# A change to a kernel

A Trainium2 kernel in raw Bass. Each change is traced through the code before it is run; then its result is given, and at the end why.

## The inputs

From the reference program:

~~~python
kernel_name = 'mk_adaln_d1_jaxref_r8_ed7e6e'
~~~

The reference program's inputs, by name, type and shape:

~~~text
L0_attn_x: float32 [16, 512, 128]
L0_attn_norm_g: float32 [128]
L0_attn_norm_b: float32 [128]
L0_attn_f_Win: float32 [512, 128]
L0_attn_f_convw: float32 [256, 1, 4]
L0_attn_f_convb: float32 [256]
L0_attn_f_Wx: float32 [40, 256]
L0_attn_f_Wdt: float32 [256, 8]
L0_attn_f_bdt: float32 [256]
L0_attn_f_Alog: float32 [256, 16]
L0_attn_f_D: float32 [256]
L0_attn_f_Wout: float32 [128, 256]
L0_attn_b_Win: float32 [512, 128]
L0_attn_b_convw: float32 [256, 1, 4]
L0_attn_b_convb: float32 [256]
L0_attn_b_Wx: float32 [40, 256]
L0_attn_b_Wdt: float32 [256, 8]
L0_attn_b_bdt: float32 [256]
L0_attn_b_Alog: float32 [256, 16]
L0_attn_b_D: float32 [256]
L0_attn_b_Wout: float32 [128, 256]
L0_ffn_gate_w: float32 [128, 8]
L0_ffn_ew1: float32 [8, 128, 256]
L0_ffn_ew2: float32 [8, 128, 256]
L0_ffn_ew3: float32 [8, 256, 128]
L0_ffn_sw1: float32 [128, 256]
L0_ffn_sw2: float32 [128, 256]
L0_ffn_sw3: float32 [256, 128]
L0_c: float32 [16, 128]
L0_wmod: float32 [128, 768]
~~~

## The kernel

This version passes the check below. Parts that the changes do not touch are left out, as marked.

~~~python
import concourse.bass as bass
from concourse import mybir
from contextlib import ExitStack
NB, T, D = 16, 512, 128
P = 128
NT = T // P
E = 2 * D
NH = E // P
N = 16
R = 8
TAPS = 4
NX = 8
NE = NX + 1
HID = 2 * D
EPS = 1e-5
STEPS = 2 * N
PAD = TAPS - 1
KINDS = 6
U, Z, XD, DT, CP = 0, 2, 4, 5, 7
PREP = 8
PIECES = 1 + 2 * PREP + NH
POSTB, PROJ, H2T, GATE, DOWN = 0, 2, 3, 4, 5
PREP_SLOT = (19, 0)
U_AT, Z_AT, XD_AT, DT_AT, LN1P_AT, CP_AT, V_AT = 0, 4, 6, 7, 9, 9, 11
LN_SLOT, XN_SLOT = 9, 16
POST_F_SLOT = 17
POSTB_SLOT, PROJ_SLOT, FX_SLOT, LN3_SLOT, H2T_SLOT, GATE_SLOT = 1, 3, 5, 6, 9, 10
UP_SLOT, DOWN_SLOT = 10, 13
def piece(d, kind, half=0):
    return 1 + PREP * d + kind + half
def xn_piece(b):
    return 0 if isinstance(b, int) and b == 0 else PIECES * b - NH
def post_piece(b, half):
    no_xn = 1 if isinstance(b, int) and b == NB - 1 else 0
    return PIECES * b + PIECES - 1 + half - no_xn
def up_at(slot):
    k = slot - UP_SLOT
    return k if 0 <= k < 2 * NE else None
def down_at(slot):
    e, odd = divmod(slot - DOWN_SLOT, 2)
    return e if 0 <= e < NE and not odd else None
ORDER = [NX] + list(range(NX))
def adaln_mamba_moe(nc, t, out):
    f32, u32 = mybir.dt.float32, mybir.dt.uint32
    ALU, ACT = mybir.AluOpType, mybir.ActivationFunctionType
    ctx = ExitStack()
    with ctx:
        def sb(name, shape, dt=f32):
            return ctx.enter_context(nc.sbuf_tensor(name, shape, dt))
        def ps(name, shape):
            return ctx.enter_context(nc.psum_tensor(name, shape, f32))
        def sem(name):
            return ctx.enter_context(nc.semaphore(name))
        ident = sb("ident", [P, P])
        iota8 = sb("iota8", [P, NX])
# ... lines 56 to 58 left out
        bdt = [sb(f"bdt{d}", [P, NH]) for d in range(2)]
# ... lines 60 to 79 left out
        modF = sb("modF", [P, 2, D])
        modC = sb("modC", [D, 2])
        x = sb("x", [P, NT, D])
        st = sb("st", [P, NT, 6])
        stat = sb("stat", [P, NT, 6])
        mhalf = sb("mhalf", [P, NT])
        rstd = sb("rstd", [P, NT])
        z1 = sb("z1", [P, NT, D])
        xn = sb("xn", [P, NT, D])
        xnT = sb("xnT", [D, T + 2 * PAD])
        h1K = sb("h1K", [P, NT, D])
        xR = sb("xR", [P, NT, D])
        diag = sb("diag", [P, 2, NH, P])
# ... lines 93 to 97 left out
        cc = [sb(f"cc{d}", [P, NT, N]) for d in range(2)]
        xb = sb("xb", [P, NH, T])
        ab = sb("ab", [P, NH, T])
        dt_ = [sb(f"dt{d}", [P, NH, T]) for d in range(2)]
# ... lines 102 to 107 left out
        def part(buf, rows, lo, shape):
            flat = buf.rearrange("p a b c -> p (a b c)") if len(buf.shape) == 4 else buf.rearrange("p a b -> p (a b)")
            size = 1
            for k in shape:
                size *= k
            flat = flat[0:rows, lo:lo + size]
            if len(shape) == 1:
                return flat
            if len(shape) == 2:
                return flat.rearrange("p (a b) -> p a b", b=shape[1])
            return flat.rearrange("p (a b c) -> p a b c", b=shape[1], c=shape[2])
# ... lines 119 to 126 left out
        x2 = sb("x2", [P, NT, D])
        stF = sb("stF", [P, NT, 6])
        statF = sb("statF", [P, NT, 6])
        rstdF = sb("rstdF", [P, NT])
# ... lines 131 to 136 left out
        topf = sb("topf", [P, NT, 2])
# ... lines 138 to 140 left out
        gw = sb("gw", [P, 2, NT])
        hot = sb("hot", [P, 2, NT, NX])
        hotw = sb("hotw", [P, 2, NT, NX])
        wts = sb("wts", [P, NT, NX])
# ... lines 145 to 153 left out
        psP = ps("psP", [P, T])
# ... lines 155 to 157 left out
        b_dram = nc.dram_tensor("b_rows", (2, N, T), f32, kind="Internal").ap()
        mod_dram = nc.dram_tensor("mod_table", (NB, KINDS * D), f32, kind="Internal").ap()
        loaded = sem("loaded")
        diag_ok = sem("diag_ok")
        const_ok = sem("const_ok")
# ... lines 163 to 174 left out
        lnA = sem("lnA")
        rstdA = sem("rstdA")
        zA = sem("zA")
# ... lines 178 to 180 left out
        pP_free = sem("pP_free")
        th_s = sem("th_s")
        silu_s = sem("silu_s")
        sp_s = sem("sp_s")
        dt_s = sem("dt_s")
# ... lines 186 to 197 left out
        lnF = sem("lnF")
        rstdF_s = sem("rstdF_s")
        zF_s = sem("zF_s")
        gate_s = sem("gate_s")
# ... lines 202 to 204 left out
        F0_free = sem("F0_free")
        F1_free = sem("F1_free")
        pf_s = sem("pf_s")
        act_s = sem("act_s")
        facc_s = sem("facc_s")
        gw_s = sem("gw_s")
        o_s = sem("o_s")
        out_d = sem("out_d")
        GATES = 13
        GATE_D = 6
        LOADS = 16 * 29
        MOD_STEPS = 12
        CONSTS = 5
        block = ctx.enter_context(nc.Block())
        def wait(eng, s, value):
            if not (isinstance(value, int) and value <= 0):
                eng.wait_ge(s, value)
        def passes(eng, body):
            body(0, True, False, False)
            body(1, True, True, False)
            with eng.Fori(2, NB - 1) as b:
                body(b, True, True, False)
            body(NB - 1, True, True, True)
            body(NB, False, True, True)
        @block.sync
        def _(sp):
            small = nc.allow_non_contiguous_dma(reason="small weight columns")
            with small:
                for d in range(2):
# ... lines 234 to 245 left out
                    ):
                        sp.dma_start(dst, src).then_inc(loaded, 16)
                for dst, src in (
                    (c_nat[:, :], t["c"]),
# ... lines 250 to 262 left out
            def load(b):
                wait(sp, h1_s, 2 * b)
                sp.dma_start(x[:, :, :], t["x"][bass.ds(b, 1)].rearrange("a (k p) d -> p (a k) d", p=P))\
                    .then_inc(x_in, 16)
                row = mod_dram[bass.ds(b, 1), 0:2 * D].broadcast_to([P, 2 * D])
                sp.dma_start(modA[:, :, :].rearrange("p k d -> p (k d)"), row).then_inc(modA_in, 16)
            def rows_out(b, d):
                sp.wait_ge(pP_free, PIECES * b + piece(d, XD) + 1)
                sp.dma_start(b_dram[d], xd[R:R + N, :]).then_inc(brow_out, 16)
            def rows_in(b, d, pair):
                used = 2 * (N * b + N * d // 2 + pair - 1)
                if pair == 0:
                    sp.wait_ge(brow_out, 16 * (2 * b + d + 1))
                wait(sp, bt_s, used)
                src = b_dram[d, 2 * pair:2 * pair + 2, :].rearrange("n t -> (n t)").unsqueeze(0)
                sp.dma_start(bb[:, pair % 2, :, :].rearrange("p n t -> p (n t)"), src.broadcast_to([P, 2 * T]))\
                    .then_inc(bb_in[pair % 2], 16)
# ... lines 280 to 283 left out
            def body(b, scan, ffn, last):
                for slot in range(STEPS):
                    if scan and slot == PREP_SLOT[1] + XD_AT + 1:
                        rows_out(b, 1)
                    if scan and not last and slot == PREP_SLOT[0] + XD_AT + 1:
                        rows_out(b + 1, 0)
                    if slot % 2 == 0:
                        step = slot + 4
                        if scan and step < STEPS:
                            rows_in(b, step // N, step % N // 2)
                        elif scan and not last:
                            rows_in(b + 1, 0, (step - STEPS) // 2)
                    if slot == 0:
                        early(b, scan, ffn, last)
                    if slot == 0 and not (isinstance(b, int) and b < 2):
                        store(b - 2)
# ... lines 300 to 313 left out
            def store(fb):
                sp.wait_ge(o_s, 2 * fb + 2)
                sp.dma_start(out[bass.ds(fb, 1)].rearrange("a (k p) d -> p (a k) d", p=P), osb[:, :, :])\
                    .then_inc(out_d, 16)
# ... lines 318 to 321 left out
        def _(pool):
            g = nc.gpsimd
            g.memset(ident[:, :], 0.0).then_inc(ident_ok, 1)
            pool.wait_ge(ident_ok, 1)
            g.affine_select(out=ident[:, :], in_=ident[:, :], compare_op=ALU.not_equal, fill=1.0, base=0,
                            pattern=[[-1, P]], channel_multiplier=1).then_inc(ident_ok, 1)
            g.iota(iota8[:, :], pattern=[[1, NX]], base=0, channel_multiplier=0,
                   allow_small_or_imprecise_dtypes=True).then_inc(const_ok, 1)
            g.memset(mhalf[:, :], -0.5).then_inc(const_ok, 1)
            def over_tiles(row):
                return row.unsqueeze(1).broadcast_to([P, NT, D])
            def bmul(step, d, n):
                wait(pool, h_s, step - 1)
                if n == 0:
                    pool.wait_ge(v_s, bmul.unit)
                if n % 2 == 0:
                    pool.wait_ge(bb_in[n // 2 % 2], 64 * bmul.unit + 16 * (n // 4) - 48)
                g.tensor_tensor(bt[:, n % 2, :, :], v[d][:, :, :],
                                bb[:, n // 2 % 2, n % 2, :].unsqueeze(1).broadcast_to([P, NH, T]),
                                ALU.mult).then_inc(bt_s, 1)
            def rsqrt(dst, src):
                return g.tensor_tensor(dst, src, mhalf[:, :], ALU.pow)
            def norms(b, slot):
                if slot == LN_SLOT + 1:
                    if isinstance(b, int) and b == 0:
                        pool.wait_ge(const_ok, CONSTS)
                    pool.wait_ge(lnA, 20 * b + 10)
                    rsqrt(rstd[:, :], stat[:, :, 3]).then_inc(rstdA, 1)
                if slot == LN_SLOT + 3:
                    pool.wait_ge(zA, 8 * b + 4)
                    pool.wait_ge(modA_in, 16 * b + 16)
                    wait(pool, pP_full, xn_piece(b - 1) + 1)
                    g.tensor_tensor(xn[:, :, :], z1[:, :, :], over_tiles(modA[:, 1, :]), ALU.mult).then_inc(h1_s, 1)
                    pool.wait_ge(h1_s, 2 * b + 1)
                    g.tensor_tensor(z1[:, :, :], xn[:, :, :], over_tiles(modA[:, 0, :]), ALU.add).then_inc(h1_s, 1)
                if slot == LN_SLOT + 5:
                    pool.wait_ge(lnA, 20 * b + 20)
                    rsqrt(rstd[:, :], stat[:, :, 3]).then_inc(rstdA, 1)
            def make_v(b, d):
                pool.wait_ge(dt_s, 2 * b + d + 1)
                wait(pool, bt_s, STEPS * (b - 1) + N * (d + 1))
                g.tensor_tensor(v[d][:, :, :], u[d][:, :, :], dt_[d][:, :, :], ALU.mult).then_inc(v_s, 1)
            def output(fb):
                pool.wait_ge(facc_s, NX * NT * fb + NX * NT)
                g.tensor_tensor(fx[:, :, :], facc[:, :, :], over_tiles(modF[:, 1, :]), ALU.mult).then_inc(o_s, 1)
                pool.wait_ge(o_s, 2 * fb + 1)
                wait(pool, out_d, 16 * fb)
                g.tensor_tensor(osb[:, :, :], fx[:, :, :], x2[:, :, :], ALU.add).then_inc(o_s, 1)
            def ffn_side(fb, slot):
                if slot == FX_SLOT:
                    pool.wait_ge(F2_free, (DOWN + 1) * fb + PROJ + 1)
                    pool.wait_ge(modF_in, 48 * fb + 48)
                    wait(pool, o_s, 2 * fb)
                    g.tensor_tensor(x2[:, :, :], fx[:, :, :], over_tiles(modF[:, 0, :]), ALU.mult).then_inc(x2_s, 1)
                    pool.wait_ge(x2_s, 2 * fb + 1)
                    pool.wait_ge(xR_in, 16 * fb + 16)
                    g.tensor_tensor(x2[:, :, :], x2[:, :, :], xR[:, :, :], ALU.add).then_inc(x2_s, 1)
                if slot == LN3_SLOT:
                    pool.wait_ge(lnF, 10 * fb + 10)
                    rsqrt(rstdF[:, :], statF[:, :, 3]).then_inc(rstdF_s, 1)
                k = up_at(slot - 1)
                if k is not None:
                    at = 2 * NE * fb + k
                    pool.wait_ge(pf_s, at + 1)
                    pool.wait_ge(F1_free, at + 1)
                    wait(pool, F2_full, (DOWN + NE) * fb + DOWN + k // 2 - 1 if k >= 4 else (DOWN + NE) * fb)
                    g.tensor_tensor(act[:, k // 2 % 2, k % 2, :], pf[:, k % 2, :], gf[:, k % 3, :], ALU.mult)\
                        .then_inc(act_s, 1)
            def side(b, slot, prep_b, prep_f, post_f):
                if prep_f is not None:
                    norms(prep_f, slot)
                    if slot == PREP_SLOT[0] + V_AT:
                        make_v(prep_f, 0)
                if prep_b and slot == PREP_SLOT[1] + V_AT:
                    make_v(b, 1)
            for slot in range(STEPS):
                side(-1, slot, False, 0, False)
            bmul.unit = 1
            bmul(0, 0, 0)
            def body(b, scan, ffn, last):
                for slot in range(STEPS):
                    if scan:
                        nxt = slot + 1
                        if nxt < STEPS:
                            bmul.unit = 2 * b + 1 + nxt // N
                            bmul(STEPS * b + nxt, nxt // N, nxt % N)
                        elif not last:
                            bmul.unit = 2 * b + 3
                            bmul(STEPS * b + nxt, 0, 0)
                    if slot == 0 and not (isinstance(b, int) and b < 2):
                        output(b - 2)
                    if scan:
                        side(b, slot, True, None if last else b + 1, True)
                    if ffn:
                        ffn_side(b - 1, slot)
# ... lines 417 to 419 left out
        def _(act_e):
            s = nc.scalar
            act_e.wait_ge(loaded, LOADS)
            s.activation(c_th[:, :], c_nat[:, :], ACT.Tanh, scale=0.5).then_inc(c_step, 1)
            for d in range(2):
                s.activation(aneg[d][:, :, :], alog[d][:, :, :], ACT.Exp).then_inc(halved, 1)
            act_e.wait_ge(halved, 2)
            for d in range(2):
                s.activation(aneg[d][:, :, :], aneg[d][:, :, :], ACT.Copy, scale=-1.0).then_inc(halved, 1)
# ... lines 429 to 441 left out
            def exps(step, b, d, n):
                wait(act_e, h_s, step)
                lo, hi, first = (1, T, 0) if d == 0 else (0, T - 1, T - 1)
                decay = psA[:, :].rearrange("p (k t) -> p k t", t=T)
                if n == 0:
                    act_e.wait_ge(dt_s, 2 * b + d + 1)
                    s.activation(decay[:, :, first:first + 1], zero[:, :, :], ACT.Copy).then_inc(a_s, 1)
                for half in range(NH):
                    s.activation(decay[:, half, lo:hi], dt_[d][:, half, lo:hi], ACT.Exp,
                                 scale=aneg[d][:, half, n:n + 1]).then_inc(a_s, 1)
            def take(b, pos):
                act_e.wait_ge(pP_full, PIECES * b + pos + 1)
            def silu(b, d, kind, half):
                k = 8 * b + 4 * d + kind + half
                at = kind + half
                take(b, piece(d, kind, half))
                wait(act_e, silu_s, k - 3)
                if kind == U:
                    s.activation(xh[:, at, :], psP[:, :], ACT.Identity, scale=0.5,
                                 bias=convb[d][:, half:half + 1]).then_inc(pP_free, 1)
                else:
                    s.activation(xh[:, at, :], psP[:, :], ACT.Copy, scale=0.5).then_inc(pP_free, 1)
                act_e.wait_ge(pP_free, PIECES * b + piece(d, kind, half) + 1)
                s.activation(th[:, at, :], xh[:, at, :], ACT.Tanh).then_inc(th_s, 1)
            def prep(b, d, k):
                if k - U_AT in (1, 3):
                    silu(b, d, U, (k - U_AT) // 2)
                if k == XD_AT:
                    take(b, piece(d, XD))
                    wait(act_e, brow_out, 16 * (2 * b + d))
                    s.activation(xd[:, :], psP[0:R + N, :], ACT.Copy).then_inc(pP_free, 1)
                if k == CP_AT:
                    take(b, piece(d, CP))
                    s.activation(cc[d][:, :, :], psP[:, 0:NT * N], ACT.Copy).then_inc(pP_free, 1)
                if k - DT_AT in (0, 1):
                    half = k - DT_AT
                    q = 5 * (2 * b + d)
                    take(b, piece(d, DT, half))
                    wait(act_e, dt_s, 2 * b + d)
                    s.activation(xb[:, half, :], psP[:, :], ACT.Identity,
                                 bias=bdt[d][:, half:half + 1]).then_inc(pP_free, 1)
                    act_e.wait_ge(pP_free, PIECES * b + piece(d, DT, half) + 1)
                    s.activation(ab[:, half, :], xb[:, half, :], ACT.Abs).then_inc(sp_s, 1)
                    act_e.wait_ge(sp_s, q + 2 * half + 1)
                    s.activation(ab[:, half, :], ab[:, half, :], ACT.Exp, scale=-1.0).then_inc(sp_s, 1)
                if k - Z_AT in (0, 1):
                    silu(b, d, Z, k - Z_AT)
            def ln1p(b, d):
                act_e.wait_ge(sp_s, 5 * (2 * b + d) + 4)
                s.activation(ab[:, :, :], ab[:, :, :], ACT.Ln, bias=1.0).then_inc(sp_s, 1)
            def side(b, slot, prep_b, prep_f):
                if prep_f is not None:
                    if slot == XN_SLOT:
                        act_e.wait_ge(pP_full, xn_piece(prep_f) + 1)
                        s.activation(xnT[:, PAD:PAD + T], psP[:, :], ACT.Identity, scale=norm[:, 0:1],
                                     bias=norm[:, 1:2]).then_inc(pP_free, 1)
                    prep(prep_f, 0, slot - PREP_SLOT[0])
                if prep_b:
                    prep(b, 1, slot - PREP_SLOT[1])
            def ffn_side(fb, slot):
                if slot == H2T_SLOT:
                    act_e.wait_ge(F2_full, (DOWN + NE) * fb + H2T + 1)
                    act_e.wait_ge(modF_in, 48 * fb + 48)
                    s.activation(h2T[:, :], F2[:, :], ACT.Identity, scale=modC[:, 1:2], bias=modC[:, 0:1])\
                        .then_inc(F2_free, 1)
                if slot == GATE_SLOT + 2:
                    act_e.wait_ge(gate_s, GATES * fb + GATE_D)
                    s.activation(ge[:, :], gd[:, :], ACT.Exp).then_inc(ge_s, 1)
                k = up_at(slot)
                if k is not None:
                    at = 2 * NE * fb + k
                    act_e.wait_ge(F0_full, at + 1)
                    wait(act_e, pf_s, at - 1)
                    s.activation(tf[:, k % 2, :], F0[:, :], ACT.Tanh, scale=0.5).then_inc(F0_free, 1)
                    s.activation(hf[:, k % 2, :], F0[:, :], ACT.Copy).then_inc(F0_free, 1)
                    act_e.wait_ge(F1_full, at + 1)
                    wait(act_e, act_s, at - 2)
                    s.activation(gf[:, k % 3, :], F1[:, :], ACT.Copy).then_inc(F1_free, 1)
                if down_at(slot) == 0:
                    act_e.wait_ge(F2_full, (DOWN + NE) * fb + DOWN + 1)
                    wait(act_e, o_s, 2 * fb)
                    s.activation(facc[:, :, :], F2[:, :], ACT.Copy).then_inc(F2_free, 1)
# ... lines 524 to 529 left out
            def body(b, scan, ffn, last):
                for slot in range(STEPS):
                    nxt = slot + 1
                    if scan and nxt < STEPS:
                        exps(STEPS * b + nxt, b, nxt // N, nxt % N)
                    elif scan and not last:
                        exps(STEPS * b + nxt, b + 1, 0, 0)
                    if scan and not last and slot == PREP_SLOT[0] + LN1P_AT:
                        ln1p(b + 1, 0)
                    if scan and slot == PREP_SLOT[1] + LN1P_AT:
                        ln1p(b, 1)
                    if scan:
                        if slot == FX_SLOT + 2:
                            wait(act_e, F2_free, (DOWN + 1) * (b - 1) + PROJ + 1)
                            act_e.wait_ge(h1_s, 2 * b + 2)
                            s.activation(h1K[:, :, :], z1[:, :, :], ACT.Copy).then_inc(h1K_s, 1)
                    if ffn:
                        ffn_side(b - 1, slot)
                    if scan:
                        side(b, slot, True, None if last else b + 1)
            passes(act_e, body)
        @block.vector
        def _(dve):
# ... lines 553 to 578 left out
            dve.wait_ge(mod_v, KINDS + 2)
            w.tensor_scalar(gabs[:, :, :], gabs[:, :, :], 0.25, None, ALU.max).then_inc(mod_v, 1)
            w.tensor_scalar(gsgn[:, :, :], gsgn[:, :, :], -1.0, None, ALU.add).then_inc(mod_v, 1)
            dve.wait_ge(mod_v, KINDS + 4)
            for k in range(2):
                w.tensor_tensor(mod[:, 2 + 3 * k, :], gsgn[:, k, :], gabs[:, k, :], ALU.mult).then_inc(mod_v, 1)
            dve.wait_ge(mod_v, MOD_STEPS)
            def scan(step, d, n, unit):
                dve.wait_ge(a_s, NH * (step + 1) + unit)
                dve.wait_ge(bt_s, step + 1)
                wait(dve, pH_full, 2 * step - 2)
                order = slice(None) if d == 0 else slice(None, None, -1)
                w.tensor_tensor_scan(h[:, n % 2, :, :].rearrange("p k t -> p (k t)")[:, order], psA[:, order],
                                     bt[:, n % 2, :, :].rearrange("p k t -> p (k t)")[:, order],
                                     0.0, ALU.mult, ALU.add).then_inc(h_s, 1)
            def read_out(step, d, n, b):
                wait(dve, acc_s, NT * step)
# ... lines 596 to 600 left out
                for i in range(NT):
                    if i % 2 == 0:
                        dve.wait_ge(pH_full, 2 * step + 1 + i // 2)
                    dst, src = acc[d][:, i, :], psH[:, i * E:i * E + E]
                    c = cc[d][:, i, n:n + 1]
                    if n == 0:
                        w.tensor_scalar(dst, src, c, None, ALU.mult).then_inc(acc_s, 1)
                    else:
                        w.scalar_tensor_tensor(dst, src, c, dst, ALU.mult, ALU.add).then_inc(acc_s, 1)
            def statistics(x_, st_, stat_, sig, q):
                for i in range(NT):
                    w.bn_stats(st_[:, i, :], x_[:, i, :]).then_inc(sig, 1)
                dve.wait_ge(sig, q + 4)
                w.tensor_tensor(stat_[:, :, 0:2], st_[:, :, 1:3], st_[:, :, 4:6], ALU.add).then_inc(sig, 1)
                w.tensor_tensor(stat_[:, :, 4:5], st_[:, :, 1:2], st_[:, :, 4:5], ALU.subtract).then_inc(sig, 1)
                dve.wait_ge(sig, q + 6)
                w.tensor_scalar(stat_[:, :, 2:3], stat_[:, :, 0:1], 0.5, None, ALU.mult).then_inc(sig, 1)
                w.scalar_tensor_tensor(stat_[:, :, 5:6], stat_[:, :, 4:5], D / 4.0, stat_[:, :, 4:5],
                                       ALU.mult, ALU.mult).then_inc(sig, 1)
                dve.wait_ge(sig, q + 8)
                w.tensor_tensor(stat_[:, :, 1:2], stat_[:, :, 1:2], stat_[:, :, 5:6], ALU.add).then_inc(sig, 1)
                dve.wait_ge(sig, q + 9)
                w.tensor_scalar(stat_[:, :, 3:4], stat_[:, :, 1:2], 1.0 / D, EPS, ALU.mult, ALU.add).then_inc(sig, 1)
            def normalize(dst, x_, stat_, rstd_, sig):
                for i in range(NT):
                    w.tensor_scalar(dst[:, i, :], x_[:, i, :], stat_[:, i, 2:3], rstd_[:, i:i + 1],
                                    ALU.subtract, ALU.mult).then_inc(sig, 1)
            def norms(b, slot):
                if slot == LN_SLOT:
                    dve.wait_ge(x_in, 16 * b + 16)
                    wait(dve, zA, 8 * b)
                    statistics(x, st, stat, lnA, 20 * b)
                if slot == LN_SLOT + 2:
                    dve.wait_ge(rstdA, 2 * b + 1)
                    wait(dve, h1K_s, b)
                    normalize(z1, x, stat, rstd, zA)
                if slot == LN_SLOT + 4:
                    dve.wait_ge(h1_s, 2 * b + 2)
                    dve.wait_ge(zA, 8 * b + 4)
                    statistics(z1, st, stat, lnA, 20 * b + 10)
                if slot == LN_SLOT + 6:
                    dve.wait_ge(rstdA, 2 * b + 2)
                    normalize(xn, z1, stat, rstd, zA)
            def silu(b, d, kind, half):
                k = 8 * b + 4 * d + kind + half
                dve.wait_ge(th_s, k + 1)
                if d == 0:
                    wait(dve, pP_full, post_piece(b - 1, half) + 1)
                else:
                    wait(dve, F2_full, (DOWN + NE) * (b - 1) + POSTB + half + 1)
                dst = (u if kind == U else zs)[d][:, half, :]
                w.scalar_tensor_tensor(dst, th[:, kind + half, :], 1.0, xh[:, kind + half, :], ALU.add, ALU.mult).then_inc(silu_s, 1)
            def prep(b, d, k):
                if k - U_AT in (3, 5):
                    silu(b, d, U, (k - U_AT - 3) // 2)
                if k == DT_AT + 3:
                    dve.wait_ge(sp_s, 5 * (2 * b + d) + 5)
                    w.scalar_tensor_tensor(dt_[d][:, :, :], xb[:, :, :], 0.0, ab[:, :, :], ALU.max, ALU.add)\
                        .then_inc(dt_s, 1)
                if k - Z_AT in (2, 3):
                    silu(b, d, Z, k - Z_AT - 2)
            def gate_y(b, d, half):
                if d == 0:
                    dve.wait_ge(pP_full, post_piece(b, half) + 1)
                    wait(dve, F2_full, (DOWN + NE) * (b - 1) + PROJ + 1)
                    src, sig = psP, pP_free
                else:
                    dve.wait_ge(F2_full, (DOWN + NE) * b + POSTB + half + 1)
                    src, sig = F2, F2_free
                dve.wait_ge(silu_s, 8 * b + 4 * d + 4)
                w.tensor_tensor(yg[d][:, half, :], src[:, :], zs[d][:, half, :], ALU.mult).then_inc(sig, 1)
            def gate(fb):
                q = GATES * fb
                dve.wait_ge(F2_full, (DOWN + NE) * fb + GATE + 1)
                w.tensor_copy(gl[:, :, :], F2[:, 0:NT * NX]).then_inc(F2_free, 1)
                dve.wait_ge(F2_free, (DOWN + 1) * fb + GATE + 1)
                w.tensor_copy(gl2[:, :, :], gl[:, :, :]).then_inc(gate_s, 1)
                for i in range(NT):
                    w.max(top[:, i, :], gl[:, i, :]).then_inc(gate_s, 1)
                dve.wait_ge(gate_s, q + 5)
                w.tensor_tensor(gd[:, :], top[:, :, 1], top[:, :, 0], ALU.subtract).then_inc(gate_s, 1)
                for i in range(NT):
                    w.max_index(topi[:, i, :], top[:, i, :], gl2[:, i, :]).then_inc(gate_s, 1)
                dve.wait_ge(gate_s, q + 10)
                w.tensor_copy(topf[:, :, :], topi[:, :, 0:2]).then_inc(gate_s, 1)
                dve.wait_ge(gate_s, q + 11)
                for j in range(2):
                    w.tensor_tensor(hot[:, j, :, :], iota8[:, :].unsqueeze(1).broadcast_to([P, NT, NX]),
                                    topf[:, :, j:j + 1].broadcast_to([P, NT, NX]), ALU.is_equal).then_inc(gate_s, 1)
            def gate_weights(fb):
                q = 6 * fb
                dve.wait_ge(ge_s, fb + 1)
                w.tensor_scalar(gs[:, :], ge[:, :], 1.0, None, ALU.add).then_inc(gw_s, 1)
                dve.wait_ge(gw_s, q + 1)
                w.reciprocal(gw[:, 0, :], gs[:, :]).then_inc(gw_s, 1)
                dve.wait_ge(gw_s, q + 2)
                w.tensor_tensor(gw[:, 1, :], gw[:, 0, :], ge[:, :], ALU.mult).then_inc(gw_s, 1)
                dve.wait_ge(gate_s, GATES * fb + GATES)
                dve.wait_ge(gw_s, q + 3)
                for j in range(2):
                    w.tensor_tensor(hotw[:, j, :, :], hot[:, j, :, :],
                                    gw[:, j, :].unsqueeze(2).broadcast_to([P, NT, NX]), ALU.mult).then_inc(gw_s, 1)
                dve.wait_ge(gw_s, q + 5)
                wait(dve, facc_s, NX * NT * fb)
                w.tensor_tensor(wts[:, :, :], hotw[:, 0, :, :], hotw[:, 1, :, :], ALU.add).then_inc(gw_s, 1)
            def expert_silu(fb, slot):
                k = up_at(slot - 1)
                if k is not None:
                    at = 2 * NE * fb + k
                    dve.wait_ge(F0_free, 2 * at + 2)
                    wait(dve, act_s, at - 1)
                    w.scalar_tensor_tensor(pf[:, k % 2, :], tf[:, k % 2, :], 1.0, hf[:, k % 2, :],
                                           ALU.add, ALU.mult).then_inc(pf_s, 1)
            def ffn_side(fb, slot):
                if slot - POSTB_SLOT in (0, 1):
                    gate_y(fb, 1, slot - POSTB_SLOT)
                if slot == FX_SLOT:
                    dve.wait_ge(F2_full, (DOWN + NE) * fb + PROJ + 1)
                    dve.wait_ge(h1K_s, fb + 1)
                    wait(dve, o_s, 2 * fb)
                    w.tensor_tensor(fx[:, :, :], F2[:, :].rearrange("p (k c) -> p k c", c=D), h1K[:, :, :], ALU.add)\
                        .then_inc(F2_free, 1)
                if slot == LN3_SLOT:
                    dve.wait_ge(x2_s, 2 * fb + 2)
                    wait(dve, zF_s, NT * fb)
                    statistics(x2, stF, statF, lnF, 10 * fb)
                if slot == LN3_SLOT + 1:
                    dve.wait_ge(rstdF_s, fb + 1)
                    wait(dve, F2_full, (DOWN + NE) * fb)
                    normalize(zF, x2, statF, rstdF, zF_s)
                if slot == GATE_SLOT + 1:
                    gate(fb)
                if slot == GATE_SLOT + 3:
                    gate_weights(fb)
                e = down_at(slot - 1)
                if e:
                    dve.wait_ge(F2_full, (DOWN + NE) * fb + DOWN + e + 1)
                    if e == 1:
                        dve.wait_ge(F2_free, (DOWN + 1) * fb + DOWN + 1)
                        dve.wait_ge(gw_s, 6 * fb + 6)
                    wait(dve, facc_s, NX * NT * fb + NT * (e - 1))
                    for i in range(NT):
                        w.scalar_tensor_tensor(facc[:, i, :], F2[:, i * D:i * D + D],
                                               wts[:, i, ORDER[e]:ORDER[e] + 1], facc[:, i, :],
                                               ALU.mult, ALU.add).then_inc(facc_s, 1)
            def side(b, slot, prep_b, prep_f, post_f):
                if prep_f is not None:
                    norms(prep_f, slot)
                    prep(prep_f, 0, slot - PREP_SLOT[0])
                if prep_b:
                    prep(b, 1, slot - PREP_SLOT[1])
            for slot in range(STEPS):
                side(-1, slot, False, 0, False)
            dve.wait_ge(const_ok, CONSTS)
            def body(b, scan_, ffn, last):
                for slot in range(STEPS):
                    step = STEPS * b + slot
                    if scan_:
                        scan(step, slot // N, slot % N, 2 * b + 1 + slot // N)
                    if ffn:
                        expert_silu(b - 1, slot)
                    if slot > 0 and scan_:
                        read_out(step - 1, (slot - 1) // N, (slot - 1) % N, b)
                    elif slot == 0 and ffn:
                        read_out(step - 1, 1, N - 1, b - 1)
                    if scan_:
                        side(b, slot, True, None if last else b + 1, True)
                    if ffn:
                        ffn_side(b - 1, slot)
                    if scan_ and slot - POST_F_SLOT in (0, 1):
                        gate_y(b, 0, slot - POST_F_SLOT)
# ... lines 772 to 802 left out
            def tr_h(step, n):
                pe.wait_ge(h_s, step + 1)
                for i in range(NT):
                    if i % 2 == 0:
                        wait(pe, acc_s, NT * step - NT + i + 2)
                    for half in range(NH):
                        last = m.transpose(psH[:, i * E + half * P:i * E + half * P + P],
                                           h[:, n % 2, half, i * P:i * P + P], ident[:, :])
                    if i % 2 == 1:
                        last.then_inc(pH_full, 1)
            def prep(b, d, k):
                def open_piece(kind, half=0):
                    wait(pe, pP_free, PIECES * b + piece(d, kind, half))
                if 0 <= k - U_AT < 2 * NH:
                    half, late = divmod(k - U_AT, 2)
                    if not late:
                        open_piece(U, half)
                    for j in (2, 3) if late else (0, 1):
                        lo = j if d == 0 else 2 * PAD - j
                        last = m.matmul(psP[:, :], wcT[d][:, half, j, :], xnT[:, lo:lo + T],
                                        start=(j == 0), stop=(j == TAPS - 1))
                    if late:
                        last.then_inc(pP_full, 1)
                    return
                if k == XD_AT:
                    pe.wait_ge(silu_s, 8 * b + 4 * d + 2)
                    open_piece(XD)
                    for half in range(NH):
                        last = m.matmul(psP[0:R + N, :], wxT[d][:, half, 0:R + N], u[d][:, half, :],
                                        start=(half == 0), stop=(half == NH - 1))
                    last.then_inc(pP_full, 1)
                if k == CP_AT:
                    open_piece(CP)
                    for i in range(NT):
                        for half in range(NH):
                            last = m.matmul(psP[:, i * N:(i + 1) * N], u[d][:, half, i * P:i * P + P],
                                            wxT[d][:, half, R + N:R + 2 * N], start=(half == 0), stop=(half == NH - 1))
                    last.then_inc(pP_full, 1)
                if k - DT_AT in (0, 1):
                    open_piece(DT, k - DT_AT)
                    m.matmul(psP[:, :], wdtT[d][:, k - DT_AT, :], xd[0:R, :], start=True, stop=True).then_inc(pP_full, 1)
                if k - Z_AT in (0, 1):
                    open_piece(Z, k - Z_AT)
                    m.matmul(psP[:, :], wzT[d][:, k - Z_AT, :], xnT[:, PAD:PAD + T], start=True, stop=True)\
                        .then_inc(pP_full, 1)
            def skip_and_turn(bank, d, half):
                m.matmul(bank[:, :], diag[:, d, half, :], u[d][:, half, :], start=True, stop=False)
                for i in range(NT):
                    last = m.matmul(bank[:, i * P:i * P + P], acc[d][:, i, half * P:half * P + P], ident[:, :],
                                    start=False, stop=(i == NT - 1))
                return last
            def side(b, slot, prep_b, prep_f, post_f):
                if post_f and slot in (POST_F_SLOT, POST_F_SLOT + 1):
                    half = slot - POST_F_SLOT
                    pe.wait_ge(acc_s, NT * (STEPS * b + N))
                    wait(pe, pP_free, post_piece(b, half))
                    skip_and_turn(psP, 0, half).then_inc(pP_full, 1)
                if prep_f is not None:
                    if slot == XN_SLOT:
                        pe.wait_ge(zA, 8 * prep_f + 8)
                        wait(pe, pP_free, xn_piece(prep_f))
                        for i in range(NT):
                            last = m.transpose(psP[:, i * P:i * P + P], xn[:, i, :], ident[:, :])
                        last.then_inc(pP_full, 1)
                    prep(prep_f, 0, slot - PREP_SLOT[0])
                if prep_b:
                    prep(b, 1, slot - PREP_SLOT[1])
            def ffn_side(fb, slot):
                free = (DOWN + 1) * fb
                if slot - POSTB_SLOT in (0, 1):
                    half = slot - POSTB_SLOT
                    if half == 0:
                        pe.wait_ge(acc_s, NT * (STEPS * fb + STEPS))
                        wait(pe, facc_s, NX * NT * fb)
                    else:
                        pe.wait_ge(F2_free, free + POSTB + half)
                    skip_and_turn(F2, 1, half).then_inc(F2_full, 1)
                k = up_at(slot)
                if k is not None:
                    x_, half = ORDER[k // 2], k % 2
                    at = 2 * NE * fb + k
                    if k == 0:
                        pe.wait_ge(F2_free, free + H2T + 1)
                    wait(pe, F0_free, 2 * at)
                    m.matmul(F0[:, :], w1[:, x_, half * P:half * P + P], h2T[:, :], start=True, stop=True)\
                        .then_inc(F0_full, 1)
                    wait(pe, F1_free, at)
                    m.matmul(F1[:, :], w2[:, x_, half * P:half * P + P], h2T[:, :], start=True, stop=True)\
                        .then_inc(F1_full, 1)
# ... lines 892 to 929 left out
            def body(b, scan_, ffn, last):
                for slot in range(STEPS):
                    step = STEPS * b + slot
                    if (slot > 0 and scan_) or (slot == 0 and ffn):
                        tr_h(step - 1, (slot - 1) % N)
                    if ffn:
                        ffn_side(b - 1, slot)
                        ffn_late(b - 1, slot)
                    if scan_:
                        side(b, slot, True, None if last else b + 1, True)
            passes(pe, body)
_NAMES = {
# ... lines 942 to 945 left out
_DIR = ["Win", "convw", "convb", "Wx", "Wdt", "bdt", "Alog", "D", "Wout"]
def kernel(**inputs):
# ... lines 948 to 953 left out
    def given(name):
        arr = _np.ascontiguousarray(inputs[name])
        arrays[f"in_{name}"] = arr
        return nc.dram_tensor(f"in_{name}", arr.shape, _mybir.dt.from_np(arr.dtype), kind="ExternalInput").ap()
# ... lines 958 to 960 left out
    out = nc.dram_tensor("out_x", (NB, T, D), _mybir.dt.float32, kind="ExternalOutput").ap()
# ... lines 962 to 965 left out
~~~

## The check

Each version is built for the chip and then run in the instruction-level simulator with its race detector on. The run must end, and the outputs must be finite and agree with the reference within bounds. A version can fail by a data race, a semaphore race, a deadlock, NaN or inf, wrong values, a read of memory that it has not written, or a refusal by the build. The simulator fills memory that was never written with NaN and refuses most reads of bytes that still belong to an earlier tile.

## Change 1, to the kernel above

~~~diff
--- before.py
+++ after.py
@@ -83,6 +83,8 @@
         st = sb("st", [P, NT, 6])
         stat = sb("stat", [P, NT, 6])
         mhalf = sb("mhalf", [P, NT])
+        epsilon = sb("epsilon", [P, NT])
+        scales = sb("scales", [P, NT, 3])
         rstd = sb("rstd", [P, NT])
         z1 = sb("z1", [P, NT, D])
         xn = sb("xn", [P, NT, D])
@@ -208,13 +210,14 @@
         act_s = sem("act_s")
         facc_s = sem("facc_s")
         gw_s = sem("gw_s")
+        wts_s = sem("wts_s")
         o_s = sem("o_s")
         out_d = sem("out_d")
-        GATES = 13
+        GATES = 11
         GATE_D = 6
         LOADS = 16 * 29
         MOD_STEPS = 12
-        CONSTS = 5
+        CONSTS = 9
         block = ctx.enter_context(nc.Block())
         def wait(eng, s, value):
             if not (isinstance(value, int) and value <= 0):
@@ -328,6 +331,9 @@
             g.iota(iota8[:, :], pattern=[[1, NX]], base=0, channel_multiplier=0,
                    allow_small_or_imprecise_dtypes=True).then_inc(const_ok, 1)
             g.memset(mhalf[:, :], -0.5).then_inc(const_ok, 1)
+            g.memset(epsilon[:, :], EPS).then_inc(const_ok, 1)
+            for k, scale in enumerate((0.5, 1.0 / D, 0.5)):
+                g.memset(scales[:, :, k:k + 1], scale).then_inc(const_ok, 1)
             def over_tiles(row):
                 return row.unsqueeze(1).broadcast_to([P, NT, D])
             def bmul(step, d, n):
@@ -339,14 +345,26 @@
                 g.tensor_tensor(bt[:, n % 2, :, :], v[d][:, :, :],
                                 bb[:, n // 2 % 2, n % 2, :].unsqueeze(1).broadcast_to([P, NH, T]),
                                 ALU.mult).then_inc(bt_s, 1)
-            def rsqrt(dst, src):
-                return g.tensor_tensor(dst, src, mhalf[:, :], ALU.pow)
+            def moments(st_, stat_, rstd_, sig, q):
+                g.tensor_tensor(stat_[:, :, 0:2], st_[:, :, 1:3], st_[:, :, 4:6], ALU.add).then_inc(sig, 1)
+                g.tensor_tensor(stat_[:, :, 2:3], st_[:, :, 1:2], st_[:, :, 4:5], ALU.subtract).then_inc(sig, 1)
+                pool.wait_ge(sig, q + 2)
+                g.tensor_tensor(stat_[:, :, 0:3], stat_[:, :, 0:3], scales[:, :, :], ALU.mult).then_inc(sig, 1)
+                pool.wait_ge(sig, q + 3)
+                g.tensor_tensor(stat_[:, :, 3:4], stat_[:, :, 2:3], stat_[:, :, 2:3], ALU.mult).then_inc(sig, 1)
+                pool.wait_ge(sig, q + 4)
+                g.tensor_tensor(stat_[:, :, 4:5], stat_[:, :, 1:2], stat_[:, :, 3:4], ALU.add).then_inc(sig, 1)
+                pool.wait_ge(sig, q + 5)
+                g.tensor_tensor(stat_[:, :, 5], stat_[:, :, 4], epsilon[:, :], ALU.add).then_inc(sig, 1)
+                pool.wait_ge(sig, q + 6)
+                g.tensor_tensor(rstd_[:, :], stat_[:, :, 5], mhalf[:, :], ALU.pow).then_inc(sig, 1)
             def norms(b, slot):
                 if slot == LN_SLOT + 1:
                     if isinstance(b, int) and b == 0:
                         pool.wait_ge(const_ok, CONSTS)
-                    pool.wait_ge(lnA, 20 * b + 10)
-                    rsqrt(rstd[:, :], stat[:, :, 3]).then_inc(rstdA, 1)
+                    pool.wait_ge(lnA, 8 * b + 4)
+                    wait(pool, zA, 8 * b)
+                    moments(st, stat, rstd, rstdA, 14 * b)
                 if slot == LN_SLOT + 3:
                     pool.wait_ge(zA, 8 * b + 4)
                     pool.wait_ge(modA_in, 16 * b + 16)
@@ -355,8 +373,12 @@
                     pool.wait_ge(h1_s, 2 * b + 1)
                     g.tensor_tensor(z1[:, :, :], xn[:, :, :], over_tiles(modA[:, 0, :]), ALU.add).then_inc(h1_s, 1)
                 if slot == LN_SLOT + 5:
-                    pool.wait_ge(lnA, 20 * b + 20)
-                    rsqrt(rstd[:, :], stat[:, :, 3]).then_inc(rstdA, 1)
+                    pool.wait_ge(lnA, 8 * b + 8)
+                    moments(st, stat, rstd, rstdA, 14 * b + 7)
+            def make_dt(b, d):
+                pool.wait_ge(pP_free, PIECES * b + piece(d, DT, 1) + 1)
+                pool.wait_ge(sp_s, 5 * (2 * b + d) + 5)
+                g.tensor_tensor(dt_[d][:, :, :], xb[:, :, :], ab[:, :, :], ALU.add).then_inc(dt_s, 1)
             def make_v(b, d):
                 pool.wait_ge(dt_s, 2 * b + d + 1)
                 wait(pool, bt_s, STEPS * (b - 1) + N * (d + 1))
@@ -367,7 +389,23 @@
                 pool.wait_ge(o_s, 2 * fb + 1)
                 wait(pool, out_d, 16 * fb)
                 g.tensor_tensor(osb[:, :, :], fx[:, :, :], x2[:, :, :], ALU.add).then_inc(o_s, 1)
+            def expert_weights(fb):
+                q = 5 * fb
+                pool.wait_ge(gate_s, GATES * fb + GATES)
+                for j in range(2):
+                    g.tensor_tensor(hot[:, j, :, :], iota8[:, :].unsqueeze(1).broadcast_to([P, NT, NX]),
+                                    topf[:, :, j:j + 1].broadcast_to([P, NT, NX]), ALU.is_equal).then_inc(wts_s, 1)
+                pool.wait_ge(gw_s, 3 * fb + 3)
+                pool.wait_ge(wts_s, q + 2)
+                for j in range(2):
+                    g.tensor_tensor(hotw[:, j, :, :], hot[:, j, :, :],
+                                    gw[:, j, :].unsqueeze(2).broadcast_to([P, NT, NX]), ALU.mult).then_inc(wts_s, 1)
+                pool.wait_ge(wts_s, q + 4)
+                wait(pool, facc_s, NX * NT * fb)
+                g.tensor_tensor(wts[:, :, :], hotw[:, 0, :, :], hotw[:, 1, :, :], ALU.add).then_inc(wts_s, 1)
             def ffn_side(fb, slot):
+                if slot == GATE_SLOT + 4:
+                    expert_weights(fb)
                 if slot == FX_SLOT:
                     pool.wait_ge(F2_free, (DOWN + 1) * fb + PROJ + 1)
                     pool.wait_ge(modF_in, 48 * fb + 48)
@@ -377,8 +415,9 @@
                     pool.wait_ge(xR_in, 16 * fb + 16)
                     g.tensor_tensor(x2[:, :, :], x2[:, :, :], xR[:, :, :], ALU.add).then_inc(x2_s, 1)
                 if slot == LN3_SLOT:
-                    pool.wait_ge(lnF, 10 * fb + 10)
-                    rsqrt(rstdF[:, :], statF[:, :, 3]).then_inc(rstdF_s, 1)
+                    pool.wait_ge(lnF, NT * fb + NT)
+                    wait(pool, zF_s, NT * fb)
+                    moments(stF, statF, rstdF, rstdF_s, 7 * fb)
                 k = up_at(slot - 1)
                 if k is not None:
                     at = 2 * NE * fb + k
@@ -390,8 +429,12 @@
             def side(b, slot, prep_b, prep_f, post_f):
                 if prep_f is not None:
                     norms(prep_f, slot)
+                    if slot == PREP_SLOT[0] + DT_AT + 3:
+                        make_dt(prep_f, 0)
                     if slot == PREP_SLOT[0] + V_AT:
                         make_v(prep_f, 0)
+                if prep_b and slot == PREP_SLOT[1] + DT_AT + 3:
+                    make_dt(b, 1)
                 if prep_b and slot == PREP_SLOT[1] + V_AT:
                     make_v(b, 1)
             for slot in range(STEPS):
@@ -478,10 +521,9 @@
                     q = 5 * (2 * b + d)
                     take(b, piece(d, DT, half))
                     wait(act_e, dt_s, 2 * b + d)
-                    s.activation(xb[:, half, :], psP[:, :], ACT.Identity,
+                    s.activation(ab[:, half, :], psP[:, :], ACT.Abs, bias=bdt[d][:, half:half + 1]).then_inc(sp_s, 1)
+                    s.activation(xb[:, half, :], psP[:, :], ACT.Relu,
                                  bias=bdt[d][:, half:half + 1]).then_inc(pP_free, 1)
-                    act_e.wait_ge(pP_free, PIECES * b + piece(d, DT, half) + 1)
-                    s.activation(ab[:, half, :], xb[:, half, :], ACT.Abs).then_inc(sp_s, 1)
                     act_e.wait_ge(sp_s, q + 2 * half + 1)
                     s.activation(ab[:, half, :], ab[:, half, :], ACT.Exp, scale=-1.0).then_inc(sp_s, 1)
                 if k - Z_AT in (0, 1):
@@ -607,39 +649,27 @@
                         w.tensor_scalar(dst, src, c, None, ALU.mult).then_inc(acc_s, 1)
                     else:
                         w.scalar_tensor_tensor(dst, src, c, dst, ALU.mult, ALU.add).then_inc(acc_s, 1)
-            def statistics(x_, st_, stat_, sig, q):
+            def statistics(x_, st_, sig):
                 for i in range(NT):
                     w.bn_stats(st_[:, i, :], x_[:, i, :]).then_inc(sig, 1)
-                dve.wait_ge(sig, q + 4)
-                w.tensor_tensor(stat_[:, :, 0:2], st_[:, :, 1:3], st_[:, :, 4:6], ALU.add).then_inc(sig, 1)
-                w.tensor_tensor(stat_[:, :, 4:5], st_[:, :, 1:2], st_[:, :, 4:5], ALU.subtract).then_inc(sig, 1)
-                dve.wait_ge(sig, q + 6)
-                w.tensor_scalar(stat_[:, :, 2:3], stat_[:, :, 0:1], 0.5, None, ALU.mult).then_inc(sig, 1)
-                w.scalar_tensor_tensor(stat_[:, :, 5:6], stat_[:, :, 4:5], D / 4.0, stat_[:, :, 4:5],
-                                       ALU.mult, ALU.mult).then_inc(sig, 1)
-                dve.wait_ge(sig, q + 8)
-                w.tensor_tensor(stat_[:, :, 1:2], stat_[:, :, 1:2], stat_[:, :, 5:6], ALU.add).then_inc(sig, 1)
-                dve.wait_ge(sig, q + 9)
-                w.tensor_scalar(stat_[:, :, 3:4], stat_[:, :, 1:2], 1.0 / D, EPS, ALU.mult, ALU.add).then_inc(sig, 1)
             def normalize(dst, x_, stat_, rstd_, sig):
                 for i in range(NT):
-                    w.tensor_scalar(dst[:, i, :], x_[:, i, :], stat_[:, i, 2:3], rstd_[:, i:i + 1],
+                    w.tensor_scalar(dst[:, i, :], x_[:, i, :], stat_[:, i, 0:1], rstd_[:, i:i + 1],
                                     ALU.subtract, ALU.mult).then_inc(sig, 1)
             def norms(b, slot):
                 if slot == LN_SLOT:
                     dve.wait_ge(x_in, 16 * b + 16)
-                    wait(dve, zA, 8 * b)
-                    statistics(x, st, stat, lnA, 20 * b)
+                    wait(dve, rstdA, 14 * b)
+                    statistics(x, st, lnA)
                 if slot == LN_SLOT + 2:
-                    dve.wait_ge(rstdA, 2 * b + 1)
+                    dve.wait_ge(rstdA, 14 * b + 7)
                     wait(dve, h1K_s, b)
                     normalize(z1, x, stat, rstd, zA)
                 if slot == LN_SLOT + 4:
                     dve.wait_ge(h1_s, 2 * b + 2)
-                    dve.wait_ge(zA, 8 * b + 4)
-                    statistics(z1, st, stat, lnA, 20 * b + 10)
+                    statistics(z1, st, lnA)
                 if slot == LN_SLOT + 6:
-                    dve.wait_ge(rstdA, 2 * b + 2)
+                    dve.wait_ge(rstdA, 14 * b + 14)
                     normalize(xn, z1, stat, rstd, zA)
             def silu(b, d, kind, half):
                 k = 8 * b + 4 * d + kind + half
@@ -653,10 +683,6 @@
             def prep(b, d, k):
                 if k - U_AT in (3, 5):
                     silu(b, d, U, (k - U_AT - 3) // 2)
-                if k == DT_AT + 3:
-                    dve.wait_ge(sp_s, 5 * (2 * b + d) + 5)
-                    w.scalar_tensor_tensor(dt_[d][:, :, :], xb[:, :, :], 0.0, ab[:, :, :], ALU.max, ALU.add)\
-                        .then_inc(dt_s, 1)
                 if k - Z_AT in (2, 3):
                     silu(b, d, Z, k - Z_AT - 2)
             def gate_y(b, d, half):
@@ -682,27 +708,17 @@
                 for i in range(NT):
                     w.max_index(topi[:, i, :], top[:, i, :], gl2[:, i, :]).then_inc(gate_s, 1)
                 dve.wait_ge(gate_s, q + 10)
+                wait(dve, wts_s, 5 * fb)
                 w.tensor_copy(topf[:, :, :], topi[:, :, 0:2]).then_inc(gate_s, 1)
-                dve.wait_ge(gate_s, q + 11)
-                for j in range(2):
-                    w.tensor_tensor(hot[:, j, :, :], iota8[:, :].unsqueeze(1).broadcast_to([P, NT, NX]),
-                                    topf[:, :, j:j + 1].broadcast_to([P, NT, NX]), ALU.is_equal).then_inc(gate_s, 1)
             def gate_weights(fb):
-                q = 6 * fb
+                q = 3 * fb
+                wait(dve, wts_s, 5 * fb)
                 dve.wait_ge(ge_s, fb + 1)
                 w.tensor_scalar(gs[:, :], ge[:, :], 1.0, None, ALU.add).then_inc(gw_s, 1)
                 dve.wait_ge(gw_s, q + 1)
                 w.reciprocal(gw[:, 0, :], gs[:, :]).then_inc(gw_s, 1)
                 dve.wait_ge(gw_s, q + 2)
                 w.tensor_tensor(gw[:, 1, :], gw[:, 0, :], ge[:, :], ALU.mult).then_inc(gw_s, 1)
-                dve.wait_ge(gate_s, GATES * fb + GATES)
-                dve.wait_ge(gw_s, q + 3)
-                for j in range(2):
-                    w.tensor_tensor(hotw[:, j, :, :], hot[:, j, :, :],
-                                    gw[:, j, :].unsqueeze(2).broadcast_to([P, NT, NX]), ALU.mult).then_inc(gw_s, 1)
-                dve.wait_ge(gw_s, q + 5)
-                wait(dve, facc_s, NX * NT * fb)
-                w.tensor_tensor(wts[:, :, :], hotw[:, 0, :, :], hotw[:, 1, :, :], ALU.add).then_inc(gw_s, 1)
             def expert_silu(fb, slot):
                 k = up_at(slot - 1)
                 if k is not None:
@@ -722,10 +738,10 @@
                         .then_inc(F2_free, 1)
                 if slot == LN3_SLOT:
                     dve.wait_ge(x2_s, 2 * fb + 2)
-                    wait(dve, zF_s, NT * fb)
-                    statistics(x2, stF, statF, lnF, 10 * fb)
+                    wait(dve, rstdF_s, 7 * fb)
+                    statistics(x2, stF, lnF)
                 if slot == LN3_SLOT + 1:
-                    dve.wait_ge(rstdF_s, fb + 1)
+                    dve.wait_ge(rstdF_s, 7 * fb + 7)
                     wait(dve, F2_full, (DOWN + NE) * fb)
                     normalize(zF, x2, statF, rstdF, zF_s)
                 if slot == GATE_SLOT + 1:
@@ -737,7 +753,7 @@
                     dve.wait_ge(F2_full, (DOWN + NE) * fb + DOWN + e + 1)
                     if e == 1:
                         dve.wait_ge(F2_free, (DOWN + 1) * fb + DOWN + 1)
-                        dve.wait_ge(gw_s, 6 * fb + 6)
+                        dve.wait_ge(wts_s, 5 * fb + 5)
                     wait(dve, facc_s, NX * NT * fb + NT * (e - 1))
                     for i in range(NT):
                         w.scalar_tensor_tensor(facc[:, i, :], F2[:, i * D:i * D + D],
~~~

### Trace

1. Hunks in order.
 - New SBUF `epsilon` [P,NT] and `scales` [P,NT,3], 64 bytes per partition.
 - New semaphore `wts_s`; GATES 13→11, CONSTS 5→9.
 - Pool gains four memsets on `const_ok`.
 - `rsqrt` becomes `moments`, seven Pool instructions over `st`, `stat`, `rstd` (and the F set) on `rstdA`/`rstdF_s`.
 - Pool gains `make_dt` (`xb`, `ab`, `dt_`) and `expert_weights` (`hot`, `hotw`, `wts`, `topf`, `gw`).
 - ScalarE's DT piece computes Abs and then Relu, both from `psP`.
 - VectorE's `statistics` shrinks to four `bn_stats`; its dt, hot, hotw and wts instructions go. Mean moves from column 2 to column 0.
 - Thresholds change on `lnA`, `lnF`, `rstdA`, `rstdF_s`, `gw_s` and `gate_s`.

2. Constants. Pool used to give `const_ok` two increments (iota, mhalf) of five; the other three sit in lines left out. Four more make nine, so CONSTS = 9 matches. Pool waits for it in `norms` at b=0, before the first use of `scales`, `epsilon` or `iota8`. Every column k=0..2 of `scales` is written.

3. Arithmetic of `moments`. Columns 0:2 become mean sum and M2 sum; column 2 becomes the mean difference d. The multiply by (0.5, 1/D, 0.5) gives mean, M2/D and d/2. Column 3 is d²/4, column 4 is the variance, column 5 adds EPS, and the power of -0.5 goes to `rstd`. The old form was (M2 + d²·D/4)/D + EPS, the same value. `normalize` now reads `stat_[:, :, 0:1]`, the scaled mean. Increments: two, then five single ones, total 7. Waits at q+2 through q+6 cover each dependent read; the in-place multiply reads and writes one identical pattern.

4. Is `st` overwritten while Pool reads it? At b=1, LN_SLOT, VectorE runs `wait(dve, rstdA, 14 * b)` = 14, both units of b=0. For the second statistics in a pass, VectorE has passed `rstdA, 14*b+7` at LN_SLOT+2. `lnA` counts 4 and 4, so 8b+4 and 8b+8 fit. That holds for b=0 (4, 8), b=7 (60, 64) and b=15 (124, 128).

5. Is `stat` or `rstd` overwritten while `normalize` reads it? First unit: `wait(pool, zA, 8 * b)`. Second unit: Pool passed `zA, 8*b+4` at LN_SLOT+3. The removed `dve.wait_ge(zA, 8*b+4)` is covered through `h1_s, 2*b+2`, which Pool raises after that same wait. F set: `wait(pool, zF_s, NT * fb)` guards `statF`/`rstdF`, and `wait(dve, rstdF_s, 7 * fb)` guards `stF`. All reuse is guarded.

6. `make_dt` timing. DT_AT is 7 (the piece kind DT is 5), so it runs at offset 10: slot 29 for d=0, slot 10 for d=1. ScalarE's `ln1p` is at offset 9 and `make_v` at 11. `sp_s` gets Abs, Exp, Abs, Exp, Ln = 5 per unit, matching `5*(2b+d)+5`. `pP_free` at `piece(d, DT, 1)+1` is 8 for b=0, d=0: xn is piece 0, then pieces 1 to 7. TensorE opens each piece only after the previous is freed, so one increment meets that value.

7. Can `dt_[d]` be overwritten while `exps` reads it? VectorE used to know this from `a_s`. Pool at slot 29 has just passed `wait(pool, h_s, step - 1)` for step S+30, so scans through S+28 are finished, and each of those waited for its `a_s`. The d=0 exps end at S+15. For d=1 at slot 10, Pool knows scans through S+9, past all of the previous pass. The earlier `make_v` read was waited for by `v_s, bmul.unit`. That closes the overwrite. In the other direction, ScalarE's `wait(act_e, dt_s, 2*b+d)` protects `xb` and `ab`.

8. ScalarE now reads `psP` twice, and only Relu increments `pP_free`. Could TensorE overwrite `psP` while Abs still reads? Abs is issued earlier on the same engine. The Trainium skill's PSUM page states that the ScalarE, VectorE and GpSimdE queues are strict FIFO and that engine-attached updates fire on instruction completion. So Relu's increment comes after Abs has had its turn. The printed code already relies on the like for VectorE: ScalarE waits `gate_s` at GATE_D = 6 while four later `max_index` add to the same semaphore. This is the thinnest ordering in the change. Exp's in-place use of `ab` follows `sp_s, q + 2*half + 1`, Abs's own increment. Values: relu(x) + ln(1+exp(-|x|)) is softplus, as before. Abs and Relu with a [P,1] bias from PSUM are ordinary activations.

9. Gate counts. `gate_s`: gl2 1, max 5, gd 6, max_index 10, topf 11 = GATES. `gw_s`: three per pass, Pool waits 3fb+3. `wts_s`: 2 + 2 + 1 = 5; VectorE waits 5fb+5 at e == 1. Reuse: `topf` and `gw` are rewritten after `wts_s` 5fb. `wts` is rewritten after `facc_s` NX*NT*fb, all 32 updates of the previous pass. `hot` and `hotw` stay on Pool; their last readers of the previous pass are finished, since Pool's waits on `gate_s` and `gw_s` rest on VectorE having seen `wts_s` 5fb.

10. `ge` lost VectorE's wait on `gw_s` q+3. ScalarE rewrites `ge` after `gate_s` 6, raised by gd of pass fb. VectorE had already waited `wts_s` 5(fb-1)+5 at e == 1, and Pool had waited `gw_s` 3(fb-1)+3 before that. Ordered.

11. Deadlock. Pool issues `bmul` for slot+1 before any wait of the slot.
 - Slot 10: moments needs VectorE slot 9, and `make_dt` needs ScalarE slot 9's ln1p, which precedes its H2T wait. VectorE slot 11 then needs Pool slot 10.
 - Slot 14: Pool needs VectorE slot 13 (`bn_stats`, gate_weights). That needs bt 13 (Pool slot 12), `h1_s` (Pool slot 12), act k=0 (Pool slot 11) and ge (ScalarE slot 12). VectorE first uses `wts` at slot 16.
 - Slot 29: Pool needs ScalarE slot 28, whose exps need scan 28 and so bt issued at Pool slot 27.
 - Slot 6: Pool needs `bn_stats` at VectorE slot 6, which needs `x2_s` from Pool slot 5.
 No cycle appears.

12. Legality. All new Pool operands are SBUF, as PSUM is barred to it. Pool already ran two-tensor mult, add and pow, with broadcasts. The skill does not say whether Pool's two-tensor form accepts `is_equal` or `subtract`; nothing printed refuses them.

13. Left-out lines (early, ffn_late, kernel, read_out, buffers built with `part`) could hold an old threshold or an overlay; no printed line shows one.

14. Weighing. Counts, values, reuse and progress all close. The riskiest new access is Abs reading `psP` with only Relu's `.then_inc(pP_free, 1)` behind it, closed by ScalarE's FIFO order. Next is Pool's write of `dt_`, closed by `wait(pool, h_s, step - 1)`. A pass is expected.

Verdict before the run: it passes the check (chance of passing: 82 in 100).

### Result

The version was refused by the build.

~~~text
AssertionError: tensor_tensor on nc.gpsimd: is_equal with in0 dt.float32, in1 dt.float32 and out dt.float32 has no Pool-engine datapath: with a floating-point out the Pool engine runs only pow, or add, subtract and mult on floating-point inputs (neuron-cc: NCC_IBIR766 "the Pool engine only supports pow/add/subtract/mult for float TensorTensor", or NCC_IXCG966 / NCC_IXCG083 when in0 is a 32- or 64-bit integer); use nc.vector.tensor_tensor
  line 227, in passes: body(1, True, True, False)
  line 459, in body: ffn_side(b - 1, slot)
  line 408, in ffn_side: expert_weights(fb)
  line 396, in expert_weights: g.tensor_tensor(hot[:, j, :, :], iota8[:, :].unsqueeze(1).broadcast_to([P, NT, NX]),
~~~

## Trying a fix

The build refuses line 396, in `expert_weights`: `g.tensor_tensor` with `ALU.is_equal`, where `iota8`, `topf` and `hot` are all float32. The message allows Pool, with a floating-point output, only pow, or add, subtract and mult on floating-point inputs. Change 1 moved this comparison from VectorE's `gate`; step 12 left its legality open. Lines 408, 459 and 227 are the callers, up to pass 1, the first with `ffn`. The other new Pool two-tensor instructions use the allowed operations. The comparison needs an engine that has it, and the message names VectorE. So only the two `hot` instructions return to `gate`: `gate_s` again counts 13 per pass, and `wts_s` counts 3 (two `hotw`, one `wts`). The `hotw` products and the `wts` sum stay on Pool.

~~~diff
--- before.py
+++ after.py
@@ -214,5 +214,5 @@
         o_s = sem("o_s")
         out_d = sem("out_d")
-        GATES = 11
+        GATES = 13
         GATE_D = 6
         LOADS = 16 * 29
@@ -391,15 +391,11 @@
                 g.tensor_tensor(osb[:, :, :], fx[:, :, :], x2[:, :, :], ALU.add).then_inc(o_s, 1)
             def expert_weights(fb):
-                q = 5 * fb
+                q = 3 * fb
                 pool.wait_ge(gate_s, GATES * fb + GATES)
-                for j in range(2):
-                    g.tensor_tensor(hot[:, j, :, :], iota8[:, :].unsqueeze(1).broadcast_to([P, NT, NX]),
-                                    topf[:, :, j:j + 1].broadcast_to([P, NT, NX]), ALU.is_equal).then_inc(wts_s, 1)
                 pool.wait_ge(gw_s, 3 * fb + 3)
-                pool.wait_ge(wts_s, q + 2)
                 for j in range(2):
                     g.tensor_tensor(hotw[:, j, :, :], hot[:, j, :, :],
                                     gw[:, j, :].unsqueeze(2).broadcast_to([P, NT, NX]), ALU.mult).then_inc(wts_s, 1)
-                pool.wait_ge(wts_s, q + 4)
+                pool.wait_ge(wts_s, q + 2)
                 wait(pool, facc_s, NX * NT * fb)
                 g.tensor_tensor(wts[:, :, :], hotw[:, 0, :, :], hotw[:, 1, :, :], ALU.add).then_inc(wts_s, 1)
@@ -709,9 +705,13 @@
                     w.max_index(topi[:, i, :], top[:, i, :], gl2[:, i, :]).then_inc(gate_s, 1)
                 dve.wait_ge(gate_s, q + 10)
-                wait(dve, wts_s, 5 * fb)
+                wait(dve, wts_s, 3 * fb)
                 w.tensor_copy(topf[:, :, :], topi[:, :, 0:2]).then_inc(gate_s, 1)
+                dve.wait_ge(gate_s, q + 11)
+                for j in range(2):
+                    w.tensor_tensor(hot[:, j, :, :], iota8[:, :].unsqueeze(1).broadcast_to([P, NT, NX]),
+                                    topf[:, :, j:j + 1].broadcast_to([P, NT, NX]), ALU.is_equal).then_inc(gate_s, 1)
             def gate_weights(fb):
                 q = 3 * fb
-                wait(dve, wts_s, 5 * fb)
+                wait(dve, wts_s, 3 * fb)
                 dve.wait_ge(ge_s, fb + 1)
                 w.tensor_scalar(gs[:, :], ge[:, :], 1.0, None, ALU.add).then_inc(gw_s, 1)
@@ -754,5 +754,5 @@
                     if e == 1:
                         dve.wait_ge(F2_free, (DOWN + 1) * fb + DOWN + 1)
-                        dve.wait_ge(wts_s, 5 * fb + 5)
+                        dve.wait_ge(wts_s, 3 * fb + 3)
                     wait(dve, facc_s, NX * NT * fb + NT * (e - 1))
                     for i in range(NT):
~~~

VectorE ran this same comparison before the change, and it already waits for `const_ok` before its passes. Pool reads `hot` after `gate_s` reaches 13 for the pass; VectorE rewrites it only after `wts_s` 3*fb, which covers the previous pass's `hotw` reads. The counts 2 + 1 match every `wts_s` wait. The refusal came before any simulation, so a second fault may show, most likely around `psP` read by Abs with only Relu's increment behind it. A pass is more likely. Chance of passing: 80 in 100.

The patched version passed the check.

The run confirms that the comparison builds on VectorE and that the counts 13 and 3 hold in the simulator; the patched version was not run on a chip. The patch cures the fault and gives up one part of the change: the two `hot` instructions leave Pool. The wait on `wts_s` stands before the `topf` copy, one instruction earlier than `hot` needs, since Pool no longer reads `topf`.

## Why change 1 failed

The rule comes from the build: a two-tensor instruction on Pool that writes floating point has a short list of arithmetic operations, and a comparison is not on it. Before the change the comparison was a `w.tensor_tensor` on VectorE, and that choice of engine protected it. The instruction is refused as it is constructed, so no wait or count could have saved it.

On a chip. The build refuses this version, so no program exists and nothing reaches a chip.

The trace in hindsight. Step 12 went wrong. It asked whether Pool accepts `is_equal` or `subtract` and closed with "nothing printed refuses them", so an open legality question was treated as settled because no rule had been found. Step 14 then left it out of the ranking and named the Abs read of `psP` as the riskiest access; the patched version keeps that access and passes.

The printed code held a warning sign, though not the rule itself. Every printed Pool `tensor_tensor` in the kernel before the change uses `mult`, `add` or `pow`; Pool's one printed comparison is in `affine_select`, a different instruction; and the printed `is_equal` stood on VectorE. `ALU.is_equal` and `ALU.subtract` were therefore both new to Pool's two-tensor form in the printed code. The build allows `subtract` and refuses `is_equal`, so half of the doubt was right.

The recounts in steps 2, 3, 6 and 9 hold for the version they describe. They could not bear on a refusal of one instruction.

To carry over. When a `tensor_tensor` moves from VectorE to Pool, check its ALU operation against what Pool's `tensor_tensor` accepts for those dtypes: by this message, a floating-point output allows only pow, or add, subtract and mult on floating-point inputs. A `tensor_tensor` comparison such as `is_equal` with a float32 output is refused on Pool, and the message names `nc.vector.tensor_tensor` for it.
